# A change to a kernel

A Trainium2 kernel in raw Bass. Each change is traced through the code before it is run; then its result is given, and at the end why.

## The inputs

The reference program's inputs, by name, type and shape:

~~~text
x: float32 [6250, 256]
src: int32 [200000]
dst: int32 [200000]
L0_gnn_W: float32 [256, 256]
L0_gnn_att_src: float32 [4, 64]
L0_gnn_att_dst: float32 [4, 64]
L0_mix_W_qkv: float32 [256, 768]
L0_mix_b_qkv: float32 [768]
L0_mix_W_out: float32 [256, 256]
L0_mix_b_out: float32 [256]
L0_ffn_Wr: float32 [256, 8]
L0_ffn_br: float32 [8]
L0_ffn_W1: float32 [8, 256, 256]
L0_ffn_b1: float32 [8, 256]
L0_ffn_g1: float32 [8, 256]
L0_ffn_be1: float32 [8, 256]
L0_ffn_m1: float32 [8, 256]
L0_ffn_v1: float32 [8, 256]
L0_ffn_W2: float32 [8, 256, 256]
L0_ffn_b2: float32 [8, 256]
L0_ffn_g2: float32 [8, 256]
L0_ffn_be2: float32 [8, 256]
L0_ffn_m2: float32 [8, 256]
L0_ffn_v2: float32 [8, 256]
L0_ffn_Wo: float32 [8, 256, 256]
L0_ffn_bo: float32 [8, 256]
~~~

## The kernel

This version passes the check below. Parts that the changes do not touch are left out, as marked.

~~~python
from contextlib import ExitStack
import numpy as np
import concourse.bass as bass
from concourse import mybir
ALU = mybir.AluOpType
ACT = mybir.ActivationFunctionType
AX = mybir.AxisListType.X
F32 = mybir.dt.float32
BF16 = mybir.dt.bfloat16
I32 = mybir.dt.int32
I16 = mybir.dt.int16
P = 128
N, D = 6250, 256
HEADS, HD = 4, 64
NB = -(-N // P)
NPAD = NB * P
EDGES = 200000
CH = 4
GE = CH * P
NG = -(-EDGES // GE)
NX = NB - 1
SV = 8
NS = -(-(NG + NX) // SV)
NVT = 448
VT = NVT // P + 1
NGP = NG + 1
IT = -(-NGP * CH // P)
LROWS = NVT
ROWS = max(NGP, IT * P * P // GE)
RING, PACE = 16, 2
XB, PB = 3, 4
NODST = 7000
BIG = 1.0e34
HC = HD + 1
RW = HEADS * HC
TW = RW + HEADS
AW = RW + 2 * HEADS
MW = 2 * D + 2
E, LN_EPS, BN_EPS, DIV_EPS, NORM_EPS = 8, 1e-5, 1e-3, 1e-7, 1e-12
IB = 7
NI = NB // IB
IN_ = IB * P
HN = IN_ // 2
SLOPE = 0.2
ONE = 1
KP = -(-NB // 2)
PRE = 4
FIN = KP - PRE
C_ID, C_IOTA, C_VALID, C_BOUND, C_THR, C_W = 0, P, 2 * P, 2 * P + NB, 2 * P + NB + 1, 2 * P + NB + 2
def bc(ap, axis, n):
    a = ap.unsqueeze(axis)
    shape = list(a.shape)
    shape[axis] = n
    return a.to_broadcast(shape)
def settle(eng, sem):
    eng.sem_inc(sem, 1)
class Mem:
# ... lines 58 to 60 left out
    def sb(self, name, shape, dt=F32):
        return self.ctx.enter_context(self.nc.sbuf_tensor(name, shape, dt))
    def ps(self, name, shape, dt=F32):
        return self.ctx.enter_context(self.nc.psum_tensor(name, shape, dt))
    def sem(self, name):
        Mem.sems.append(self.nc.alloc_semaphore(name=name))
        return Mem.sems[-1]
# ... lines 68 to 94 left out
def prepare(nc, io, dr, K):
    with ExitStack() as ctx:
        m = Mem(nc, ctx)
        W = Given(m, io, K)
# ... lines 99 to 120 left out
        x7 = [m.sb(f"x7_{q}", [P, IB, D]) for q in range(XB)]
        xt7 = [m.sb(f"xt7_{q}", [P, IB, 2, P]) for q in range(XB)]
        stats = m.sb("stats", [P, IB, 6])
        mv = m.sb("mv", [P, NB, 2])
# ... lines 125 to 134 left out
        consts_in, first_in, srcs_in, stored, table_stored, bq_stored = map(m.sem, (
            "consts_in", "first_in", "srcs_in", "dst_stored", "table_stored", "bq_stored"))
# ... lines 137 to 148 left out
        rows = [min(P, NVT - t * P) for t in range(VT)]
        SB = -(-IT // CH)
# ... lines 151 to 158 left out
            def _(sp):
                def turned(c):
                    sp.dma_start(xt7[c % XB][:].rearrange("p j k n -> p j (k n)"),
                                 io["xt"][whole(c)].rearrange("j p c -> p j c")).then_inc(xt_in[c % XB], 16)
                def plain(c):
                    sp.dma_start(x7[c % XB][:], nodes(io["x"], c * IB, IB)).then_inc(x_in[c % XB], 16)
                sp.dma_start(first_i[:], io["firsts"].partition_broadcast(P)).then_inc(first_in, 16)
                sp.dma_start(K.cst[:], io["cst"]).then_inc(consts_in, 16)
                sp.dma_start(nv[:], io["visits"].partition_broadcast(P)).then_inc(consts_in, 16)
                for c in range(XB):
                    plain(c)
                    turned(c)
                    if c == 1:
                        sp.dma_start(srcs[:], io["src"].rearrange("g e -> (g e)")[0:IT * P * P]
                                     .rearrange("(t p e) -> p t e", p=P, e=P)).then_inc(srcs_in, 16)
                for c in range(XB, NI):
                    sp.wait_ge(stats_d, (c - XB + 1) * IB)
                    plain(c)
                    sp.wait_ge(proj_d, (c - XB + 1) * IB)
                    turned(c)
                    if c == XB:
                        for t in range(VT):
                            sp.wait_ge(rows_in[t], 16)
                            sp.dma_start(dr["dst"][t * P:t * P + rows[t], :], xrows[0:rows[t], t, 0:GE]).then_inc(stored, 16)
                sp.wait_ge(bq_ready, 1)
                sp.dma_start(dr["bq"].rearrange("(o c) -> o c", o=1), bq[0:1, :]).then_inc(bq_stored, 16)
                sp.wait_ge(stored, 16 * VT)
                sp.wait_ge(bq_stored, 16)
                sp.wait_ge(table_stored, 16 * (NI + 1))
            @block.gpsimd
            def _(pool):
                pool.memset(K.acc[:, :, HD:RW:HC], 1.0).then_inc(acc_ones, 1)
                for c in K.later:
                    pool.sem_inc(c, ONE)
                for c, n in K.ahead:
                    pool.sem_inc(c, n)
                pool.wait_ge(gidx_d, 1)
                pool.wait_ge(rows_set, 1)
                settle(pool, ready_p)
                for t in range(VT):
                    pool.indirect_dma_start(xrows[0:rows[t], t, 0:GE], None, io["dst"],
                                            bass.IndirectOffsetOnAxis(ap=gidx[0:rows[t], t:t + 1], axis=0)).then_inc(rows_in[t], 16)
# ... lines 201 to 203 left out
                def rows_of(c, j):
                    b = c * IB + j
                    if j == 0:
                        pe.wait_ge(xt_in[c % XB], 16 * (c // XB) + 16)
                    if b >= PB:
                        pe.wait_ge(rows_d, b - PB + 1)
                    for kh in range(2):
                        mm = pe.matmul(ps_p[b % PB][:, 0:AW], xt7[c % XB][:, j, kh, :], wcat[:, kh, :], start=(kh == 0), stop=(kh == 1))
                    mm.then_inc(proj_d, 1)
# ... lines 213 to 531 left out
ATTEND_COUNTS = """
# ... lines 533 to 538 left out
def attend(nc, io, dr, K):
    with ExitStack() as ctx:
        m = Mem(nc, ctx)
        xg = K.xg
        OCT = 8
# ... lines 544 to 565 left out
        NM = 3 * HEADS + 1
        FF, FM = CH * HEADS * SV, CH * HEADS * SV + SV * NM
# ... lines 568 to 579 left out
        small = m.sb("small_a", [P, 6, IB])
# ... lines 581 to 595 left out
        YV = CH - 1
# ... lines 597 to 620 left out
        assert sum(len(mixes(s)) for s in range(NS)) == NB and mixes(NS - 1)[-1] == NB - 1
        FREE = (NS - 1)
# ... lines 623 to 625 left out
            def _(pool):
                def stage(q, at):
                    pool.tensor_copy(idx[q][:], K.ix[:, at]).then_inc(idx_d, 1)
                def octet(q, o, first, more):
                    pool.wait_ge(idx_d, ONE + o + 1)
                    settle(pool, settled)
                    for u in range(min(OCT, NG - o * OCT)):
                        if u % PACE == 0:
                            free = pool.value_load(K.freed[0:1, bass.ds(o * (OCT // PACE) + u // PACE, 1)],
                                                   min_val=ONE, max_val=ONE + NG + NX)
                            pool.wait_ge(y_d, free)
                            pool.wait_ge(ya_d, free)
                            settle(pool, settled)
                        for j in range(CH):
                            if j == CH - 1 and not (first and u == 0):
                                pool.wait_ge(got[(u - 1) % 2], o * (16 * CH * OCT // 2) + 16 * CH * ((u - 1) // 2 + 1))
                                pool.sem_inc(landed, 1)
                            c = u * CH + j
                            pool.indirect_dma_start(
                                xg[:, q * OCT + u, j, :], None, dr["table"],
                                bass.IndirectOffsetOnAxis(ap=idx[q][:, c:c + 1], axis=0)).then_inc(got[u % 2], 16)
                        if u == OCT // 2 and more:
                            stage(1 - q, bass.ds(o * (OCT * CH) + OCT * CH, OCT * CH))
                stage(0, slice(0, OCT * CH))
                for o in range(NGP // OCT):
                    octet(o % 2, o, o == 0, o + 1 < NGP // OCT)
                pool.wait_ge(got[(NG - 1) % 2], 16 * CH * ((NG + 1) // 2))
                pool.sem_inc(landed, 1)
                for c in K.exp.values():
                    pool.sem_inc(c, ONE)
                pool.sem_inc(K.exp["hidden_done"], 4)
# ... lines 657 to 733 left out
                def turned(p, n):
                    act.wait_ge(ho_d, ONE + n(SV // 2) + (p + 1))
                    act.copy(hot_t[:, 2 * p:2 * p + 2, :].rearrange("p v n -> p (v n)"), ps_o[p % 2][:]).then_inc(ht_d, 1)
# ... lines 737 to 1176 left out
                def bias(p):
                    n = width(p)
                    dve.wait_ge(k_d, ONE + p + 1)
                    bank = first_bank(p) if p < PRE else ps_q
                    for k in range(n):
                        at = bank[:, k * D:(k + 1) * D]
                        biased = dve.scalar_tensor_tensor(at, at, rstd[:, 2 * p + k:2 * p + k + 1], K.bk[:], ALU.mult, ALU.add)
                    biased.then_inc(kb_d, 1)
# ... lines 1185 to 1226 left out
                def split(k, src, n):
                    part = [pair[:, t, k * HEADS:(k + 1) * HEADS, :].rearrange("p h v -> p (h v)") for t in range(3)]
                    rest, done = pair_rest[:, k, :], 8 if k == 0 else 4
                    yield dve.tensor_copy(part[0], src).then_inc(pp_d, 1)
                    dve.wait_ge(pp_d, ONE + n(8) + (done - 3))
                    yield dve.tensor_tensor(rest, src, part[0], ALU.subtract).then_inc(pp_d, 1)
                    dve.wait_ge(pp_d, ONE + n(8) + (done - 2))
                    yield dve.tensor_copy(part[1], rest).then_inc(pp_d, 1)
                    dve.wait_ge(pp_d, ONE + n(8) + (done - 1))
                    yield dve.tensor_tensor(part[2], rest, part[1], ALU.subtract).then_inc(pp_d, 1)
# ... lines 1237 to 1259 left out
EXPERT_COUNTS = """
    node_products node_reads hidden_products hidden_done expert_products expert_added
    q_small1 q_small2 q_small7 q_small8 q_small9 q_root q_small3 q_small4 q_small5 q_small6
    z_based den_done gat_done z_done stats_done_e aggr_done_e var_done_e std_done_e
    rstd_done_e zn_done zt_done lg_done lg_max lg_less lg_exp lg_sum lg_rec wts_done biased settled_e stored
    half_var half_std half_rstd""".split()
def experts(nc, io, dr, K):
    with ExitStack() as ctx:
        m = Mem(nc, ctx)
# ... lines 1269 to 1271 left out
        h1, h2, zt, yb, x7, q7, t7 = K.h1, K.h2, K.zt, K.yb, K.x7, K.q7, K.t7
        bo = m.sb("bo", [P, E, D])
        wts = [m.sb(f"wts{q}", [P, IB, E]) for q in range(2)]
        lg = m.sb("lg", [P, IB, E])
        small = m.sb("small", [P, 10, IB])
        den = m.sb("den", [P, IB, HEADS])
        stats = m.sb("stats_e", [P, IB, 6])
        mv = m.sb("mv_e", [P, IB, 2])
        ps_h = [m.ps(f"ps_h{i}", [P, 512]) for i in range(4)]
        ps_y = [m.ps(f"ps_ye{i}", [P, 512]) for i in range(2)]
        ps_n = [m.ps(f"ps_n{i}", [P, 512]) for i in range(2)]
        w_in = [m.sem(f"experts_in{e}") for e in range(E)]
        bo_in, mix_in, out_d = m.sem("bo_in"), m.sem("mix_in"), m.sem("out_stored")
        S = K.exp
        HALF = (IB + 1) // 2
        NPR = 2 * IB
        HB = 8
        def stages(eng, node, expert):
            for g in range(NI):
                q, more = g % 2, g + 1 < NI
                t = lambda c, g=g: g * c
                for e in range(E):
                    expert(e, q, t)
                    if more and e < 5:
                        node(e, 1 - q, lambda c: t(c) + c, t)
                    if e in (5, 6):
                        node(e, q, t, None)
        with nc.Block() as block:
            @block.sync
            def _(sp):
                def node(k, q, t, before):
                    if k == 0:
                        sp.wait_ge(S["z_done"], ONE + before(IB) + IB)
                        sp.dma_start(t7[:], dr["mix"][t(IN_):t(IN_) + IN_, :].rearrange("(j p) c -> p j c", p=P)).then_inc(mix_in, 16)
                def expert(e, q, t):
                    if e == E - 1:
                        last = t(1) == NI - 1
                        for lo, hi in ((0, HALF), (HALF, IB)) if last else ((0, IB),):
                            sp.wait_ge(S["expert_added"], ONE + t(E * IB) + (E - 1) * IB + hi)
                            sp.dma_start(io["out"][t(IN_) + lo * P:t(IN_) + hi * P, :].rearrange("(j p) c -> p j c", p=P),
                                         yb[q][:, lo:hi, :]).then_inc(out_d, 16)
                        if not last:
                            sp.wait_ge(out_d, t(16) + 16)
                            sp.sem_inc(S["stored"], 1)
                for e in range(E):
                    for dst, name in ((w1, "w1"), (w2, "w2"), (wo, "wo")):
                        sp.dma_start(dst[:, :, e, :], io[name][:, :, e, :]).then_inc(w_in[e], 16)
                    if e == 1:
                        sp.dma_start(bo[:].rearrange("p e d -> p (e d)"),
                                     io["b_o"].rearrange("e d -> (e d)").partition_broadcast(P)).then_inc(bo_in, 16)
                stages(sp, node, expert)
                sp.wait_ge(out_d, 16 * (NI + 1))
            @block.tensor
            def _(pe):
                ident = K.cst[:, C_ID:C_ID + P]
                def node(k, q, t, before):
                    if k not in (3, 4):
                        return
                    for j in range(IB):
                        f = (k - 3) * IB + j
                        bank = ps_n[f % 2]
                        pe.wait_ge(S["node_reads"], ONE + t(NPR) + (f if j == 0 else f - 1))
                        if k == 3:
                            pe.wait_ge(S["zn_done"], ONE + t(IB) + (j + 1))
                            for kh in range(2):
                                mm = pe.transpose(bank[:, kh * P:(kh + 1) * P], x7[:, j, kh * P:(kh + 1) * P], ident)
                        else:
                            for kh in range(2):
                                mm = pe.matmul(bank[:, 0:E], zt[q][:, kh, j * P:(j + 1) * P], K.wr[:, kh, :], start=(kh == 0), stop=(kh == 1))
                        mm.then_inc(S["node_products"], 1)
                def turns(q, t, lo, hi):
                    for j in range(lo, hi):
                        pe.wait_ge(S["node_reads"], ONE + t(NPR) + (j if j == 0 else j - 1))
                        pe.wait_ge(S["zn_done"], ONE + t(IB) + (j + 1))
                        for kh in range(2):
                            mm = pe.transpose(ps_n[j % 2][:, kh * P:(kh + 1) * P], x7[:, j, kh * P:(kh + 1) * P], ident)
                        mm.then_inc(S["node_products"], 1)
                def expert(e, q, t):
                    first = e == 0 and t(1) == 0
                    if first:
                        turns(q, t, 0, HALF)
                    elif e == 0:
                        pe.wait_ge(S["node_reads"], ONE + t(NPR) + NPR)
                    pe.wait_ge(w_in[e], 48)
                    done = t(E * HB) + (e * HB)
                    for layer in range(2):
                        wl, src = ((w1, zt[q]), (w2, h1))[layer]
                        for half in range(2):
                            if first and layer == 0:
                                if half == 1:
                                    turns(q, t, HALF, IB)
                                pe.wait_ge(S["node_reads"], ONE + (IB if half else HALF))
                            for mh in range(2):
                                g = layer * 4 + half * 2 + mh
                                pe.wait_ge(S["hidden_done"], ONE + done + (g + 1))
                                if layer == 1 and mh == 0:
                                    pe.wait_ge(S["hidden_done"], ONE + done + (4 + half * 2 + 2))
                                for kh in range(2):
                                    mm = pe.matmul(ps_h[g % 4][:, 0:HN], wl[:, kh, e, mh * P:(mh + 1) * P],
                                                   src[:, kh, half * HN:(half + 1) * HN], start=(kh == 0), stop=(kh == 1))
                                mm.then_inc(S["hidden_products"], 1)
                    if first:
                        node(4, q, t, None)
                    for j in range(IB):
                        if j in (0, HN // P):
                            pe.wait_ge(S["hidden_done"], ONE + done + (4 + 6 + (2 if j else 0)))
                        pe.wait_ge(S["expert_added"], ONE + t(E * IB) + (e * IB + max(j - 1, 0)))
                        for kh in range(2):
                            mm = pe.matmul(ps_y[j % 2][:, 0:D], h2[:, kh, j * P:(j + 1) * P], wo[:, kh, e, :],
                                           start=(kh == 0), stop=(kh == 1))
                        mm.then_inc(S["expert_products"], 1)
                stages(pe, node, expert)
            @block.scalar
            def _(act):
                def product(k, j, t):
                    act.wait_ge(S["node_products"], ONE + t(NPR) + ((k - 3) * IB + j + 1))
                def node(k, q, t, before):
                    if k == 0:
                        act.wait_ge(mix_in, t(16))
                        act.activation(small[:, 2, :].unsqueeze(2), t7[:, :, D + 1:D + 2], ACT.Sqrt).then_inc(S["q_root"], 1)
                    elif k == 3:
                        act.wait_ge(S["var_done_e"], ONE + t(1))
                        act.activation(small[:, 9, :], small[:, 8, :], ACT.Sqrt).then_inc(S["std_done_e"], 1)
                        turned(q, t, 0, IB)
                    elif k == 4:
                        act.wait_ge(S["lg_less"], ONE + t(1) + 1)
                        act.activation(lg[:], lg[:], ACT.Exp).then_inc(S["lg_exp"], 1)
                def turned(q, t, lo, hi):
                    for j in range(lo, hi):
                        product(3, j, t)
                        act.copy(zt[q][:, :, j * P:(j + 1) * P], ps_n[j % 2][:, 0:D].rearrange("p (k n) -> p k n", n=P)).then_inc(S["node_reads"], 1)
                def expert(e, q, t):
                    done = t(E * HB) + (e * HB)
                    first = e == 0 and t(1) == 0
                    if first:
                        for k, at in enumerate((slice(0, HALF), slice(HALF, IB))):
                            act.wait_ge(S["half_var"], ONE + k + 1)
                            act.activation(small[:, 9, at], small[:, 8, at], ACT.Sqrt).then_inc(S["half_std"], 1)
                            if k == 0:
                                turned(q, t, 0, HALF)
                    for layer in range(2):
                        for half in range(2):
                            if first and layer == 0 and half == 1:
                                turned(q, t, HALF, IB)
                            for mh in range(2):
                                g = layer * 4 + half * 2 + mh
                                act.wait_ge(S["hidden_products"], ONE + done + (g + 1))
                                c = 2 * e + mh
                                act.activation((h1, h2)[layer][:, mh, half * HN:(half + 1) * HN], ps_h[g % 4][:, 0:HN],
                                               ACT.Relu, bias=K.bnb[:, layer, c:c + 1], scale=K.bns[:, layer, c:c + 1])\
                                   .then_inc(S["hidden_done"], 1)
                    if first:
                        node(4, q, t, None)
                stages(act, node, expert)
            @block.vector
            def _(dve):
                def product(k, j, t):
                    dve.wait_ge(S["node_products"], ONE + t(NPR) + ((k - 3) * IB + j + 1))
                def bank(k, j):
                    return ps_n[((k - 3) * IB + j) % 2]
                def step(name, t, ins):
                    ins.then_inc(S[name], 1)
                    dve.wait_ge(S[name], ONE + t(1) + (0 if name.startswith("q_small") or name == "rstd_done_e" else 1))
                def gat(j, t):
                    dve.tensor_tensor(q7[:, j, :].rearrange("p (h c) -> p h c", c=HD),
                                      K.acc[:, t(IB) + j, 0:RW].rearrange("p (h c) -> p h c", c=HC)[:, :, 0:HD],
                                      bc(den[:, j, :], 2, HD), ALU.mult).then_inc(S["gat_done"], 1)
                def shares(t):
                    at = slice(t(IB), t(IB) + IB)
                    step("den_done", t, dve.reciprocal(den[:].unsqueeze(3), K.acc[:, at, 0:RW].rearrange("p j (h c) -> p j h c", c=HC)[:, :, :, HD:HC]))
                def first_nodes(q, t):
                    shares(t)
                    def half_var(k, lo, hi):
                        dve.wait_ge(S["stats_done_e"], ONE + hi)
                        for j in range(lo, hi):
                            dve.bn_aggr(mv[:, j, :], stats[:, j, :]).then_inc(S["aggr_done_e"], 1)
                        dve.wait_ge(S["aggr_done_e"], ONE + hi)
                        dve.tensor_scalar(small[:, 8, lo:hi].unsqueeze(2), mv[:, lo:hi, 1:2], LN_EPS, None, ALU.add).then_inc(S["half_var"], 1)
                    def half_norm(k, lo, hi):
                        dve.wait_ge(S["half_std"], ONE + k + 1)
                        dve.reciprocal(small[:, 9, lo:hi], small[:, 9, lo:hi]).then_inc(S["half_rstd"], 1)
                        dve.wait_ge(S["half_rstd"], ONE + k + 1)
                        for j in range(lo, hi):
                            dve.tensor_scalar(x7[:, j, :], yb[q][:, j, :], mv[:, j, 0:1], small[:, 9, j:j + 1],
                                              ALU.subtract, ALU.mult).then_inc(S["zn_done"], 1)
                    for j in range(IB):
                        gat(j, t)
                        dve.wait_ge(S["gat_done"], ONE + j + 1)
                        dve.scalar_tensor_tensor(yb[q][:, j, :], q7[:, j, :], 0.0, yb[q][:, j, :], ALU.max, ALU.add).then_inc(S["z_done"], 1)
                        dve.wait_ge(S["z_done"], ONE + j + 1)
                        dve.bn_stats(stats[:, j, :], yb[q][:, j, :]).then_inc(S["stats_done_e"], 1)
                        if j == HALF - 1:
                            half_var(0, 0, HALF)
                        if j == HALF:
                            half_norm(0, 0, HALF)
                    half_var(1, HALF, IB)
                    half_norm(1, HALF, IB)
                def node(k, q, t, before):
# ... lines 1470 to 1479 left out
                        step("q_small4", t, dve.tensor_scalar(small[:, 6, :], small[:, 5, :], NORM_EPS, None, ALU.max))
                        step("q_small5", t, dve.reciprocal(small[:, 7, :], small[:, 6, :]))
                        step("q_small6", t, dve.tensor_tensor(small[:, 5, :], small[:, 7, :], small[:, 4, :], ALU.mult))
                    elif k in (1, 2):
                        if k == 1:
                            dve.wait_ge(S["stored"], ONE + before(1))
                            shares(t)
                        for j in range(HALF) if k == 1 else range(HALF, IB):
                            dve.scalar_tensor_tensor(yb[q][:, j, :], t7[:, j, 0:D], small[:, 5, j:j + 1], t7[:, j, D + 2:MW],
                                                     ALU.mult, ALU.add).then_inc(S["z_based"], 1)
                            gat(j, t)
                            dve.wait_ge(S["z_based"], ONE + t(IB) - IB + (j + 1))
                            dve.wait_ge(S["gat_done"], ONE + t(IB) + (j + 1))
                            dve.scalar_tensor_tensor(yb[q][:, j, :], q7[:, j, :], 0.0, yb[q][:, j, :], ALU.max, ALU.add).then_inc(S["z_done"], 1)
                            if j > 0:
                                dve.bn_stats(stats[:, j - 1, :], yb[q][:, j - 1, :]).then_inc(S["stats_done_e"], 1)
                        if k == 1:
                            return
                        dve.wait_ge(S["z_done"], ONE + t(IB) + IB)
                        dve.bn_stats(stats[:, IB - 1, :], yb[q][:, IB - 1, :]).then_inc(S["stats_done_e"], 1)
                        dve.wait_ge(S["stats_done_e"], ONE + t(IB) + IB)
                        settle(dve, S["settled_e"])
                        for j in range(IB):
                            dve.bn_aggr(mv[:, j, :], stats[:, j, :]).then_inc(S["aggr_done_e"], 1)
                        dve.wait_ge(S["aggr_done_e"], ONE + t(IB) + IB)
                        dve.tensor_scalar(small[:, 8, :].unsqueeze(2), mv[:, :, 1:2], LN_EPS, None, ALU.add).then_inc(S["var_done_e"], 1)
                    elif k == 3:
                        dve.wait_ge(S["std_done_e"], ONE + t(1))
                        step("rstd_done_e", t, dve.reciprocal(small[:, 9, :], small[:, 9, :]))
                        dve.wait_ge(S["node_products"], ONE + before(NPR) + IB)
                        for j in range(IB):
                            dve.tensor_scalar(x7[:, j, :], yb[q][:, j, :], mv[:, j, 0:1], small[:, 9, j:j + 1],
                                              ALU.subtract, ALU.mult).then_inc(S["zn_done"], 1)
                    elif k == 4:
                        for j in range(IB):
                            product(k, j, t)
                            dve.tensor_tensor(lg[:, j, :], bank(k, j)[:, 0:E], K.br[:], ALU.add).then_inc(S["node_reads"], 1)
                        dve.wait_ge(S["node_reads"], ONE + t(NPR) + (k - 2) * IB)
                        step("lg_max", t, dve.tensor_reduce(small[:, 3, :], lg[:], AX, ALU.max))
                        dve.tensor_tensor(lg[:], lg[:], bc(small[:, 3, :], 2, E), ALU.subtract).then_inc(S["lg_less"], 1)
                        dve.wait_ge(S["lg_exp"], ONE + t(1) + 1)
                        step("lg_sum", t, dve.tensor_reduce(small[:, 4, :], lg[:], AX, ALU.add))
                        step("lg_rec", t, dve.reciprocal(small[:, 6, :], small[:, 4, :]))
                        dve.tensor_tensor(wts[q][:], lg[:], bc(small[:, 6, :], 2, E), ALU.mult).then_inc(S["wts_done"], 1)
                    elif k in (5, 6):
                        if k == 5:
                            dve.wait_ge(bo_in, 16)
                            dve.wait_ge(S["wts_done"], ONE + t(1) + 1)
                        dve.wait_ge(S["expert_added"], ONE + t(E * IB) + (k + 1) * IB)
                        for e in range(E // 2) if k == 5 else range(E // 2, E):
                            dve.wait_ge(S["biased"], ONE + t(E * IB) + e * IB)
                            for j in range(IB):
                                dve.scalar_tensor_tensor(yb[q][:, j, :], bo[:, e, :], wts[q][:, j, e:e + 1], yb[q][:, j, :],
                                                         ALU.mult, ALU.add).then_inc(S["biased"], 1)
                def expert(e, q, t):
                    if e == 0 and t(1) == 0:
                        first_nodes(q, t)
                        node(4, q, t, None)
                    if e == 0:
                        dve.wait_ge(S["z_done"], ONE + t(IB) + IB)
                        dve.wait_ge(S["wts_done"], ONE + t(1) + 1)
                    elif e > 5:
                        dve.wait_ge(S["biased"], ONE + t(E * IB) + (e - 5) * (E // 2) * IB)
                    dve.wait_ge(S["expert_added"], ONE + t(E * IB) + e * IB)
                    for j in range(IB):
                        dve.wait_ge(S["expert_products"], ONE + t(E * IB) + (e * IB + j + 1))
                        dve.scalar_tensor_tensor(yb[q][:, j, :], ps_y[j % 2][:, 0:D], wts[q][:, j, e:e + 1], yb[q][:, j, :],
                                                 ALU.mult, ALU.add).then_inc(S["expert_added"], 1)
                stages(dve, node, expert)
def graph_layer(nc, io):
    with ExitStack() as ctx:
        m = Mem(nc, ctx)
        Mem.sems = []
        dr = {"dst": nc.dram_tensor("list_dst", [LROWS, GE], I32).ap(),
              "table": nc.dram_tensor("edge_table", [NPAD, TW], F32).ap(),
              "bq": nc.dram_tensor("bq_row", [D], F32).ap(),
              "mix": nc.dram_tensor("mix_rows", [NPAD, MW], F32).ap()}
        class K:
            cst = m.sb("cst", [P, C_W])
            cstb = m.sb("cstb", [P, 2 * P], BF16)
            acc = m.sb("acc", [P, NB, AW])
            wq, wvo = (m.sb(n, [P, 2, D]) for n in ("wq", "wvo"))
            kvw = m.sb("kvw", [P, 2, D + 1])
            cb = m.sb("cb", [P, D])
            rs = m.sb("rs", [P, 2, NB])
            bns, bnb = (m.sb(n, [P, 2, 2 * E]) for n in ("bns", "bnb"))
            wr, br = m.sb("wr", [P, 2, E]), m.sb("br", [P, E])
        K.att = {n: m.count(n) for n in ["settled_a", "settled_act"] + ATTEND_COUNTS}
        K.mix_out = m.sem("mix_out")
        K.later = m.counts
        K.ahead = ((K.mix_out, 16), (K.att["dst_scaled"], 1))
        Mem.sems = []
        with ExitStack() as lists:
            ml = Mem(nc, lists)
            tables = ml.sb("tables", [P, 3, NVT * CH], BF16)
            K.rel, K.last = tables[:, 0, :], tables[:, 1, :]
            K.brk = tables[:, 2, :].rearrange("p (s h v) -> p s h v", h=HEADS, v=SV)
            K.ix = ml.sb("ix", [P, IT * P], I16)
            K.blk, K.slot = ml.sb("blk", [1, NVT // 4], I32), ml.sb("slot", [1, NVT // 4], I32)
            K.need = ml.sb("need", [1, NVT], I32)
            K.freed = ml.sb("freed", [1, NGP // PACE], I32)
            K.wk, K.bk, K.bvw = ml.sb("wk", [P, 2, D]), ml.sb("bk", [P, D]), ml.sb("bvw", [P, D])
            prepare(nc, io, dr, K)
            Mem.clear(nc)
            K.exp = {n: m.sem("s_" + n) for n in EXPERT_COUNTS}
            K.xg = ml.sb("xg", [P, RING, CH, TW])
            ring = K.xg[:].rearrange("p r j c -> p (r j c)")
            top = RING * CH * TW
            def room(at, size, form, **sizes):
                return ring[:, at:at + size].rearrange(form, **sizes)
            K.t7 = room(top - IB * MW, IB * MW, "p (j c) -> p j c", c=MW)
            K.x7 = room(top - IB * (MW + D), IB * D, "p (j c) -> p j c", c=D)
            K.yb = [room(top - IB * (MW + 2 * D), IB * D, "p (j c) -> p j c", c=D), room(0, IB * D, "p (j c) -> p j c", c=D)]
            K.q7 = room(IB * D, IB * D, "p (j c) -> p j c", c=D)
            K.zt = [room((2 + q) * IB * D, 2 * IN_, "p (k n) -> p k n", n=IN_) for q in range(2)]
            K.h2 = room(4 * IB * D, 2 * IN_, "p (k n) -> p k n", n=IN_)
            K.h1 = tables[:].rearrange("p k c -> p (k c)")[:, 0:4 * IN_].bitcast(F32).rearrange("p (k n) -> p k n", n=IN_)
            assert 5 * IB * D <= top - IB * (MW + 2 * D) and top // 2 <= top - IB * (MW + 2 * D)
            attend(nc, io, dr, K)
            experts(nc, io, dr, K)
def kernel(**inputs):
# ... lines 1601 to 1603 left out
    def rows(w):
        return np.ascontiguousarray(w.reshape(2, P, -1).transpose(1, 0, 2))
    def expert_rows(w):
        return np.ascontiguousarray(w.reshape(E, 2, P, D).transpose(2, 1, 0, 3))
    def channels(v):
        return v.reshape(E, 2, P).transpose(2, 0, 1).reshape(P, 2 * E)
# ... lines 1610 to 1622 left out
    given = {
# ... lines 1624 to 1626 left out
        "w_qkv": rows(a["L0_mix_W_qkv"]), "b_qkv": a["L0_mix_b_qkv"],
        "bv_col": np.ascontiguousarray(a["L0_mix_b_qkv"][2 * D:].reshape(2, P).T),
        "w_out": rows(a["L0_mix_W_out"]), "b_out": a["L0_mix_b_out"],
        "w_r": rows(a["L0_ffn_Wr"]), "b_r": a["L0_ffn_br"], "b_o": a["L0_ffn_bo"],
        "w1": expert_rows(a["L0_ffn_W1"]), "w2": expert_rows(a["L0_ffn_W2"]), "wo": expert_rows(a["L0_ffn_Wo"]),
        "bn": np.stack([channels(f[n + i]) for n in ("b", "g", "be", "m", "v") for i in "12"], axis=1),
    }
    nc = bacc.Bacc("TRN2", target_bir_lowering=False, num_devices=1)
    io = {k: nc.dram_tensor(f"in_{k}", v.shape, mybir.dt.from_np(v.dtype), kind="ExternalInput").ap()
          for k, v in given.items()}
    io["out"] = nc.dram_tensor("out_x", (NPAD, D), F32, kind="ExternalOutput").ap()
# ... lines 1638 to 1641 left out
~~~

## The check

Each version is built for the chip and then run in the instruction-level simulator with its race detector on. The run must end, and the outputs must be finite and agree with the reference within bounds. A version can fail by a data race, a semaphore race, a deadlock, NaN or inf, wrong values, a read of memory that it has not written, or a refusal by the build. The simulator fills memory that was never written with NaN and refuses most reads of bytes that still belong to an earlier tile.

## Change 1, to the kernel above

~~~diff
--- before.py
+++ after.py
@@ -1262,7 +1262,7 @@
     q_small1 q_small2 q_small7 q_small8 q_small9 q_root q_small3 q_small4 q_small5 q_small6
     z_based den_done gat_done z_done stats_done_e aggr_done_e var_done_e std_done_e
     rstd_done_e zn_done zt_done lg_done lg_max lg_less lg_exp lg_sum lg_rec wts_done biased settled_e stored
-    half_var half_std half_rstd""".split()
+    half_var half_std half_rstd logits turned""".split()
 def experts(nc, io, dr, K):
     with ExitStack() as ctx:
         m = Mem(nc, ctx)
@@ -1282,20 +1282,30 @@
         ps_n = [m.ps(f"ps_n{i}", [P, 512]) for i in range(2)]
         w_in = [m.sem(f"experts_in{e}") for e in range(E)]
         bo_in, mix_in, out_d = m.sem("bo_in"), m.sem("mix_in"), m.sem("out_stored")
+        wr_in, blocks_in = m.sem("router_rows_in"), m.sem("blocks_in")
+        QD = P // 4
+        zr = q7.rearrange("p j c -> p (j c)")
+        zr_at = zr.rearrange("p (k i c) -> p k i c", i=4, c=QD)
+        x7_at = x7.rearrange("p k j (i c) -> p (k j) i c", c=QD)
         S = K.exp
         HALF = (IB + 1) // 2
         NPR = 2 * IB
         HB = 8
+        FIRST_BIAS = {1: (0,), 3: (1,), 4: (2,), 5: (3,), 6: (4, 5, 6, 7)}
+        LATER_BIAS = {1: (3,), 5: (4,), 6: (5, 6, 7)}
+        EARLY = 3
+        def biases(g, e):
+            return (FIRST_BIAS if g == 0 else LATER_BIAS).get(e, ())
+        def biased_before(g, e):
+            return (EARLY if g else 0) + sum(len(biases(g, k)) for k in range(e))
         def stages(eng, node, expert):
             for g in range(NI):
                 q, more = g % 2, g + 1 < NI
                 t = lambda c, g=g: g * c
                 for e in range(E):
                     expert(e, q, t)
-                    if more and e < 5:
+                    if more:
                         node(e, 1 - q, lambda c: t(c) + c, t)
-                    if e in (5, 6):
-                        node(e, q, t, None)
         with nc.Block() as block:
             @block.sync
             def _(sp):
@@ -1303,6 +1313,11 @@
                     if k == 0:
                         sp.wait_ge(S["z_done"], ONE + before(IB) + IB)
                         sp.dma_start(t7[:], dr["mix"][t(IN_):t(IN_) + IN_, :].rearrange("(j p) c -> p j c", p=P)).then_inc(mix_in, 16)
+                    elif k == 2:
+                        sp.wait_ge(S["zn_done"], ONE + t(IB) + IB)
+                        for i in range(4):
+                            for d in range(4):
+                                sp.dma_start(zr_at[d * QD:(d + 1) * QD, :, i, :], x7_at[i * QD:(i + 1) * QD, :, d, :]).then_inc(blocks_in, 16)
                 def expert(e, q, t):
                     if e == E - 1:
                         last = t(1) == NI - 1
@@ -1319,39 +1334,34 @@
                     if e == 1:
                         sp.dma_start(bo[:].rearrange("p e d -> p (e d)"),
                                      io["b_o"].rearrange("e d -> (e d)").partition_broadcast(P)).then_inc(bo_in, 16)
+                for e in range(E):
+                    sp.dma_start(K.wrt[e], io["w_rt"][e].partition_broadcast(P)).then_inc(wr_in, 16)
                 stages(sp, node, expert)
                 sp.wait_ge(out_d, 16 * (NI + 1))
             @block.tensor
             def _(pe):
                 ident = K.cst[:, C_ID:C_ID + P]
                 def node(k, q, t, before):
-                    if k not in (3, 4):
-                        return
+                    pass
+                def router(q):
                     for j in range(IB):
-                        f = (k - 3) * IB + j
-                        bank = ps_n[f % 2]
-                        pe.wait_ge(S["node_reads"], ONE + t(NPR) + (f if j == 0 else f - 1))
-                        if k == 3:
-                            pe.wait_ge(S["zn_done"], ONE + t(IB) + (j + 1))
-                            for kh in range(2):
-                                mm = pe.transpose(bank[:, kh * P:(kh + 1) * P], x7[:, j, kh * P:(kh + 1) * P], ident)
-                        else:
-                            for kh in range(2):
-                                mm = pe.matmul(bank[:, 0:E], zt[q][:, kh, j * P:(j + 1) * P], K.wr[:, kh, :], start=(kh == 0), stop=(kh == 1))
+                        pe.wait_ge(S["node_reads"], ONE + (IB + j if j == 0 else IB + j - 1))
+                        for kh in range(2):
+                            mm = pe.matmul(ps_n[(IB + j) % 2][:, 0:E], zt[q][:, kh, j * P:(j + 1) * P], K.wr[:, kh, :], start=(kh == 0), stop=(kh == 1))
                         mm.then_inc(S["node_products"], 1)
                 def turns(q, t, lo, hi):
                     for j in range(lo, hi):
                         pe.wait_ge(S["node_reads"], ONE + t(NPR) + (j if j == 0 else j - 1))
                         pe.wait_ge(S["zn_done"], ONE + t(IB) + (j + 1))
                         for kh in range(2):
-                            mm = pe.transpose(ps_n[j % 2][:, kh * P:(kh + 1) * P], x7[:, j, kh * P:(kh + 1) * P], ident)
+                            mm = pe.transpose(ps_n[j % 2][:, kh * P:(kh + 1) * P], x7[:, kh, j, :], ident)
                         mm.then_inc(S["node_products"], 1)
                 def expert(e, q, t):
                     first = e == 0 and t(1) == 0
                     if first:
                         turns(q, t, 0, HALF)
                     elif e == 0:
-                        pe.wait_ge(S["node_reads"], ONE + t(NPR) + NPR)
+                        pe.wait_ge(S["turned"], ONE + t(1))
                     pe.wait_ge(w_in[e], 48)
                     done = t(E * HB) + (e * HB)
                     for layer in range(2):
@@ -1371,7 +1381,7 @@
                                                    src[:, kh, half * HN:(half + 1) * HN], start=(kh == 0), stop=(kh == 1))
                                 mm.then_inc(S["hidden_products"], 1)
                     if first:
-                        node(4, q, t, None)
+                        router(q)
                     for j in range(IB):
                         if j in (0, HN // P):
                             pe.wait_ge(S["hidden_done"], ONE + done + (4 + 6 + (2 if j else 0)))
@@ -1389,11 +1399,10 @@
                     if k == 0:
                         act.wait_ge(mix_in, t(16))
                         act.activation(small[:, 2, :].unsqueeze(2), t7[:, :, D + 1:D + 2], ACT.Sqrt).then_inc(S["q_root"], 1)
-                    elif k == 3:
+                    elif k == 2:
                         act.wait_ge(S["var_done_e"], ONE + t(1))
                         act.activation(small[:, 9, :], small[:, 8, :], ACT.Sqrt).then_inc(S["std_done_e"], 1)
-                        turned(q, t, 0, IB)
-                    elif k == 4:
+                    elif k == 6:
                         act.wait_ge(S["lg_less"], ONE + t(1) + 1)
                         act.activation(lg[:], lg[:], ACT.Exp).then_inc(S["lg_exp"], 1)
                 def turned(q, t, lo, hi):
@@ -1421,14 +1430,10 @@
                                                ACT.Relu, bias=K.bnb[:, layer, c:c + 1], scale=K.bns[:, layer, c:c + 1])\
                                    .then_inc(S["hidden_done"], 1)
                     if first:
-                        node(4, q, t, None)
+                        node(6, q, t, None)
                 stages(act, node, expert)
             @block.vector
             def _(dve):
-                def product(k, j, t):
-                    dve.wait_ge(S["node_products"], ONE + t(NPR) + ((k - 3) * IB + j + 1))
-                def bank(k, j):
-                    return ps_n[((k - 3) * IB + j) % 2]
                 def step(name, t, ins):
                     ins.then_inc(S[name], 1)
                     dve.wait_ge(S[name], ONE + t(1) + (0 if name.startswith("q_small") or name == "rstd_done_e" else 1))
@@ -1452,7 +1457,7 @@
                         dve.reciprocal(small[:, 9, lo:hi], small[:, 9, lo:hi]).then_inc(S["half_rstd"], 1)
                         dve.wait_ge(S["half_rstd"], ONE + k + 1)
                         for j in range(lo, hi):
-                            dve.tensor_scalar(x7[:, j, :], yb[q][:, j, :], mv[:, j, 0:1], small[:, 9, j:j + 1],
+                            dve.tensor_scalar(x7[:, :, j, :], yb[q][:, j, :].rearrange("p (k c) -> p k c", c=P), mv[:, j, 0:1], small[:, 9, j:j + 1],
                                               ALU.subtract, ALU.mult).then_inc(S["zn_done"], 1)
                     for j in range(IB):
                         gat(j, t)
@@ -1480,21 +1485,11 @@
                         step("q_small4", t, dve.tensor_scalar(small[:, 6, :], small[:, 5, :], NORM_EPS, None, ALU.max))
                         step("q_small5", t, dve.reciprocal(small[:, 7, :], small[:, 6, :]))
                         step("q_small6", t, dve.tensor_tensor(small[:, 5, :], small[:, 7, :], small[:, 4, :], ALU.mult))
-                    elif k in (1, 2):
-                        if k == 1:
-                            dve.wait_ge(S["stored"], ONE + before(1))
-                            shares(t)
-                        for j in range(HALF) if k == 1 else range(HALF, IB):
-                            dve.scalar_tensor_tensor(yb[q][:, j, :], t7[:, j, 0:D], small[:, 5, j:j + 1], t7[:, j, D + 2:MW],
-                                                     ALU.mult, ALU.add).then_inc(S["z_based"], 1)
-                            gat(j, t)
-                            dve.wait_ge(S["z_based"], ONE + t(IB) - IB + (j + 1))
-                            dve.wait_ge(S["gat_done"], ONE + t(IB) + (j + 1))
-                            dve.scalar_tensor_tensor(yb[q][:, j, :], q7[:, j, :], 0.0, yb[q][:, j, :], ALU.max, ALU.add).then_inc(S["z_done"], 1)
-                            if j > 0:
-                                dve.bn_stats(stats[:, j - 1, :], yb[q][:, j - 1, :]).then_inc(S["stats_done_e"], 1)
-                        if k == 1:
-                            return
+                        dve.wait_ge(S["stored"], ONE + before(1))
+                        shares(t)
+                        rows_of(q, t, 0, HALF)
+                    elif k == 1:
+                        rows_of(q, t, HALF, IB)
                         dve.wait_ge(S["z_done"], ONE + t(IB) + IB)
                         dve.bn_stats(stats[:, IB - 1, :], yb[q][:, IB - 1, :]).then_inc(S["stats_done_e"], 1)
                         dve.wait_ge(S["stats_done_e"], ONE + t(IB) + IB)
@@ -1503,48 +1498,89 @@
                             dve.bn_aggr(mv[:, j, :], stats[:, j, :]).then_inc(S["aggr_done_e"], 1)
                         dve.wait_ge(S["aggr_done_e"], ONE + t(IB) + IB)
                         dve.tensor_scalar(small[:, 8, :].unsqueeze(2), mv[:, :, 1:2], LN_EPS, None, ALU.add).then_inc(S["var_done_e"], 1)
-                    elif k == 3:
+                    elif k == 2:
                         dve.wait_ge(S["std_done_e"], ONE + t(1))
                         step("rstd_done_e", t, dve.reciprocal(small[:, 9, :], small[:, 9, :]))
-                        dve.wait_ge(S["node_products"], ONE + before(NPR) + IB)
+                        dve.wait_ge(S["node_products"], ONE + NPR)
                         for j in range(IB):
-                            dve.tensor_scalar(x7[:, j, :], yb[q][:, j, :], mv[:, j, 0:1], small[:, 9, j:j + 1],
+                            dve.tensor_scalar(x7[:, :, j, :], yb[q][:, j, :].rearrange("p (k c) -> p k c", c=P), mv[:, j, 0:1], small[:, 9, j:j + 1],
                                               ALU.subtract, ALU.mult).then_inc(S["zn_done"], 1)
-                    elif k == 4:
-                        for j in range(IB):
-                            product(k, j, t)
-                            dve.tensor_tensor(lg[:, j, :], bank(k, j)[:, 0:E], K.br[:], ALU.add).then_inc(S["node_reads"], 1)
-                        dve.wait_ge(S["node_reads"], ONE + t(NPR) + (k - 2) * IB)
-                        step("lg_max", t, dve.tensor_reduce(small[:, 3, :], lg[:], AX, ALU.max))
-                        dve.tensor_tensor(lg[:], lg[:], bc(small[:, 3, :], 2, E), ALU.subtract).then_inc(S["lg_less"], 1)
-                        dve.wait_ge(S["lg_exp"], ONE + t(1) + 1)
-                        step("lg_sum", t, dve.tensor_reduce(small[:, 4, :], lg[:], AX, ALU.add))
-                        step("lg_rec", t, dve.reciprocal(small[:, 6, :], small[:, 4, :]))
-                        dve.tensor_tensor(wts[q][:], lg[:], bc(small[:, 6, :], 2, E), ALU.mult).then_inc(S["wts_done"], 1)
-                    elif k in (5, 6):
-                        if k == 5:
-                            dve.wait_ge(bo_in, 16)
-                            dve.wait_ge(S["wts_done"], ONE + t(1) + 1)
-                        dve.wait_ge(S["expert_added"], ONE + t(E * IB) + (k + 1) * IB)
-                        for e in range(E // 2) if k == 5 else range(E // 2, E):
-                            dve.wait_ge(S["biased"], ONE + t(E * IB) + e * IB)
-                            for j in range(IB):
-                                dve.scalar_tensor_tensor(yb[q][:, j, :], bo[:, e, :], wts[q][:, j, e:e + 1], yb[q][:, j, :],
-                                                         ALU.mult, ALU.add).then_inc(S["biased"], 1)
+                        dve.wait_ge(wr_in, 16 * E)
+                        dve.wait_ge(S["zn_done"], ONE + t(IB) + IB)
+                        logits(t, 0, 2)
+                    elif k in (3, 4):
+                        logits(t, 2 * k - 4, 2 * k - 2)
+                    elif k == 5:
+                        logits(t, IB - 1, IB)
+                        dve.wait_ge(S["logits"], ONE + (t(1) - 1) * (E * IB + 1) + E * IB)
+                        dve.tensor_tensor(lg[:], lg[:], bc(K.br[:], 1, IB), ALU.add).then_inc(S["logits"], 1)
+                        dve.wait_ge(S["logits"], ONE + (t(1) - 1) * (E * IB + 1) + E * IB + 1)
+                        less_max(t)
+                        dve.wait_ge(blocks_in, 256 * t(1))
+                        dve.transpose(zt[q].rearrange("p k n -> p (k n)"), zr).then_inc(S["turned"], 1)
+                    elif k == 6:
+                        weights(q, t)
+                    elif k == 7:
+                        dve.wait_ge(S["wts_done"], ONE + t(1) + 1)
+                        for b in range(EARLY):
+                            bias(b, q, t)
+                def rows_of(q, t, lo, hi):
+                    for j in range(lo, hi):
+                        dve.scalar_tensor_tensor(yb[q][:, j, :], t7[:, j, 0:D], small[:, 5, j:j + 1], t7[:, j, D + 2:MW],
+                                                 ALU.mult, ALU.add).then_inc(S["z_based"], 1)
+                        gat(j, t)
+                        dve.wait_ge(S["z_based"], ONE + t(IB) - IB + (j + 1))
+                        dve.wait_ge(S["gat_done"], ONE + t(IB) + (j + 1))
+                        dve.scalar_tensor_tensor(yb[q][:, j, :], q7[:, j, :], 0.0, yb[q][:, j, :], ALU.max, ALU.add).then_inc(S["z_done"], 1)
+                        if j > 0:
+                            dve.bn_stats(stats[:, j - 1, :], yb[q][:, j - 1, :]).then_inc(S["stats_done_e"], 1)
+                def logits(t, lo, hi):
+                    for j in range(lo, hi):
+                        for e in range(E):
+                            k = j * E + e
+                            if k >= 4:
+                                dve.wait_ge(S["logits"], ONE + (t(1) - 1) * (E * IB + 1) + k - 3)
+                            dve.scalar_tensor_tensor(ps_n[k % 2][:, k // 2 % 2 * D:(k // 2 % 2 + 1) * D].rearrange("p (k c) -> p k c", c=P),
+                                                     x7[:, :, j, :], 1.0, K.wrt[e].rearrange("p (k c) -> p k c", c=P), ALU.mult, ALU.mult,
+                                                     accum_out=lg[:, j, e:e + 1]).then_inc(S["logits"], 1)
+                def less_max(t):
+                    step("lg_max", t, dve.tensor_reduce(small[:, 3, :], lg[:], AX, ALU.max))
+                    dve.tensor_tensor(lg[:], lg[:], bc(small[:, 3, :], 2, E), ALU.subtract).then_inc(S["lg_less"], 1)
+                def weights(q, t):
+                    dve.wait_ge(S["lg_exp"], ONE + t(1) + 1)
+                    step("lg_sum", t, dve.tensor_reduce(small[:, 4, :], lg[:], AX, ALU.add))
+                    step("lg_rec", t, dve.reciprocal(small[:, 6, :], small[:, 4, :]))
+                    dve.tensor_tensor(wts[q][:], lg[:], bc(small[:, 6, :], 2, E), ALU.mult).then_inc(S["wts_done"], 1)
+                def first_weights(q, t):
+                    for j in range(IB):
+                        dve.wait_ge(S["node_products"], ONE + IB + j + 1)
+                        dve.tensor_tensor(lg[:, j, :], ps_n[(IB + j) % 2][:, 0:E], K.br[:], ALU.add).then_inc(S["node_reads"], 1)
+                    dve.wait_ge(S["node_reads"], ONE + 2 * IB)
+                    less_max(t)
+                    weights(q, t)
+                def bias(b, q, t):
+                    dve.wait_ge(bo_in, 16)
+                    dve.wait_ge(S["biased"], ONE + t(E * IB) + b * IB)
+                    for j in range(IB):
+                        dve.scalar_tensor_tensor(yb[q][:, j, :], bo[:, b, :], wts[q][:, j, b:b + 1], yb[q][:, j, :],
+                                                 ALU.mult, ALU.add).then_inc(S["biased"], 1)
                 def expert(e, q, t):
                     if e == 0 and t(1) == 0:
                         first_nodes(q, t)
-                        node(4, q, t, None)
+                        first_weights(q, t)
                     if e == 0:
                         dve.wait_ge(S["z_done"], ONE + t(IB) + IB)
                         dve.wait_ge(S["wts_done"], ONE + t(1) + 1)
-                    elif e > 5:
-                        dve.wait_ge(S["biased"], ONE + t(E * IB) + (e - 5) * (E // 2) * IB)
+                    dve.wait_ge(S["biased"], ONE + t(E * IB) + biased_before(t(1), e) * IB)
                     dve.wait_ge(S["expert_added"], ONE + t(E * IB) + e * IB)
                     for j in range(IB):
                         dve.wait_ge(S["expert_products"], ONE + t(E * IB) + (e * IB + j + 1))
                         dve.scalar_tensor_tensor(yb[q][:, j, :], ps_y[j % 2][:, 0:D], wts[q][:, j, e:e + 1], yb[q][:, j, :],
                                                  ALU.mult, ALU.add).then_inc(S["expert_added"], 1)
+                    if biases(t(1), e):
+                        dve.wait_ge(S["expert_added"], ONE + t(E * IB) + (e + 1) * IB)
+                    for b in biases(t(1), e):
+                        bias(b, q, t)
                 stages(dve, node, expert)
 def graph_layer(nc, io):
     with ExitStack() as ctx:
@@ -1588,11 +1624,12 @@
             def room(at, size, form, **sizes):
                 return ring[:, at:at + size].rearrange(form, **sizes)
             K.t7 = room(top - IB * MW, IB * MW, "p (j c) -> p j c", c=MW)
-            K.x7 = room(top - IB * (MW + D), IB * D, "p (j c) -> p j c", c=D)
+            K.x7 = room(top - IB * (MW + D), IB * D, "p (k j c) -> p k j c", k=2, c=P)
             K.yb = [room(top - IB * (MW + 2 * D), IB * D, "p (j c) -> p j c", c=D), room(0, IB * D, "p (j c) -> p j c", c=D)]
             K.q7 = room(IB * D, IB * D, "p (j c) -> p j c", c=D)
             K.zt = [room((2 + q) * IB * D, 2 * IN_, "p (k n) -> p k n", n=IN_) for q in range(2)]
             K.h2 = room(4 * IB * D, 2 * IN_, "p (k n) -> p k n", n=IN_)
+            K.wrt = [w[:, k, :] for w in (K.wq, K.wvo, K.wk) for k in range(2)] + [K.bk[:], K.bvw[:]]
             K.h1 = tables[:].rearrange("p k c -> p (k c)")[:, 0:4 * IN_].bitcast(F32).rearrange("p (k n) -> p k n", n=IN_)
             assert 5 * IB * D <= top - IB * (MW + 2 * D) and top // 2 <= top - IB * (MW + 2 * D)
             attend(nc, io, dr, K)
@@ -1627,7 +1664,7 @@
         "w_qkv": rows(a["L0_mix_W_qkv"]), "b_qkv": a["L0_mix_b_qkv"],
         "bv_col": np.ascontiguousarray(a["L0_mix_b_qkv"][2 * D:].reshape(2, P).T),
         "w_out": rows(a["L0_mix_W_out"]), "b_out": a["L0_mix_b_out"],
-        "w_r": rows(a["L0_ffn_Wr"]), "b_r": a["L0_ffn_br"], "b_o": a["L0_ffn_bo"],
+        "w_r": rows(a["L0_ffn_Wr"]), "w_rt": np.ascontiguousarray(a["L0_ffn_Wr"].T), "b_r": a["L0_ffn_br"], "b_o": a["L0_ffn_bo"],
         "w1": expert_rows(a["L0_ffn_W1"]), "w2": expert_rows(a["L0_ffn_W2"]), "wo": expert_rows(a["L0_ffn_Wo"]),
         "bn": np.stack([channels(f[n + i]) for n in ("b", "g", "be", "m", "v") for i in "12"], axis=1),
     }
~~~

### Trace

**Step 1, the hunks.**
- Counters `logits` and `turned` join `EXPERT_COUNTS`; semaphores `wr_in` and `blocks_in` are added.
- Views `zr`/`zr_at` over `q7`, and `x7_at` over `x7`, now `[P,2,7,128]`. Bias schedules `FIRST_BIAS`, `LATER_BIAS`, `EARLY`.
- `stages`: `node` runs for e = 0..7 on the next group; the same-group call at 5 and 6 goes.
- Sync: 16 SBUF-to-SBUF block DMAs at k = 2, and 8 broadcast loads into `K.wrt`.
- PE: later-group transposes and router matmuls go; `router` serves group 0; expert 0 waits on `turned`.
- ACT: the root moves to k = 2, `Exp` to k = 6; later-group `zt` copies go.
- DVE: k = 0..7 rearranged; logits as multiplies with `accum_out`, scratch in `ps_n`; a `dve.transpose` into `zt`; biases spread out.
- `K.wrt` reuses `wq`, `wvo`, `wk`, `bk`, `bvw`; the host adds `w_rt`.

**Step 2, shapes of the reuse.** `zr` is `[128,1792]`; `zr_at` is `[128,14,4,32]`. `x7_at` merges (k j) with strides 896 and 128, so it is also `[128,14,4,32]`. Each DMA moves `[32,14,32]` both sides, partitions in dim 0 only, which is the form the Trainium skill's SBUF page allows. `K.wrt` has 3·2+2 = 8 rows of `[P,256]`; `w_rt[e]` is 256 long. `K.x7` keeps 1792 floats, so no space grows.

**Step 3, does the transpose give the old `zt`?** Block DMA: `zr[32d+b, kj, 32i+a] = x7[32i+b, kj, 32d+a]`. The VectorE transpose works within 32x32 blocks (the Trainium skill's VectorE page), so `zt[32d+a, kj, 32i+b]` gets `zr[32d+b, kj, 32i+a]`, that is `x7[32i+b, kj, 32d+a]`: channel in the partition, node along the row. With kj = 7k+j, the column in half k is 128j + node, what the old copy wrote. The values agree.

**Step 4, who orders `q7`?** `gat` writes it and z reads it. Sync waits `zn_done` at `ONE + t(IB) + IB`; group 1 needs ONE+14, group 0 having given 7. Zn follows var, which follows `stats_done_e` and `z_done`, so every read of `q7` is over. DVE waits `blocks_in >= 256 * t(1)`: 16 DMAs times 16 for group 1, 1536 for group 6. These are full totals, and the next 16 are issued only after a later zn. The next `gat` overwrites `zr` after the transpose: between them DVE waits `expert_products` of the next group, whose PE waited `turned`. Ordered.

**Step 5, `x7`.** Zn in group 1 waits `node_products >= ONE + NPR`: 7 turns plus 7 router products, so PE's reads are complete. In group 2 zn follows group 1's `blocks_in` wait and final `logits` wait. Reads by logits and by DMA both wait all seven `zn_done`. In group 0 `turns` reads `x7[:, kh, j, :]`, matching the new write shape `[P,2,128]`. No gap.

**Step 6, `zt`.** The transpose for group g+1 writes `zt[(g+1)%2]`, last read by PE in group g-1. DVE has by then seen `expert_products` of group g, and PE finishes matmuls in program order. PE in group g waits `turned >= ONE + g`; one increment per later group gives g. The removed `node_reads` wait had guarded ACT's copies, which no longer exist there.

**Step 7, logits counter.** Per group: 56 products plus one add, 57. Group 1: k = 4 waits ONE+1, product 0, which used the same quarter (`k%2`, `k//2%2`); k = 55 waits ONE+52, product 51. Pieces j 0-1, 2-3, 4-5, 6 run at k = 2, 3, 4, 5, covering 7. The add waits ONE+56, `less_max` ONE+57. Group 2 starts from 57: `(t(1) - 1) * 57`. All increments come from one in-order engine.

**Step 8, can `ps_n` collide?** Its group 0 readers and writers are PE, ACT and DVE. `first_weights` waits `node_reads >= ONE + 14`, covering ACT's 7 copies, and all router products. Afterwards only DVE touches it. The output is fp32 in PSUM and both tensor inputs are SBUF at partition 0, so no quadrant fault. Scratch offsets reach 512 floats, one bank.

**Step 9, is `accum_out` a sum, and legal?** The output is a `[P,1]` column of `lg`. The Trainium skill speaks of ops that also write out their accumulator but does not say which reduction a `scalar_tensor_tensor` with `mult, mult` performs. If it were a product the router would be wrong. Nothing printed contradicts a sum, so this stays as risk. The fp32 `transpose` on `[128,1792]` is likewise not contradicted.

**Step 10, `K.wrt` overwrite.** `bk`, `wk` and others are read in `attend`, for example `K.bk[:]` in `bias`. Sync loads over them with no wait at the head of the next `nc.Block()`. Existing loads such as `bo`, allocated after `attend`'s ExitStack frees its memory, also start there unguarded, which fits blocks being ordered, though it is not proof. The owners live in `lists`, open through `experts`. No printed expert code reads the old weights. DVE waits `wr_in >= 128`, the full eight.

**Step 11, biases.** Group 0: experts 1, 3, 4, 5, 6 emit 0, 1, 2, 3, 4-7. Before expert 7, `biased_before(0,7)` = 8. Node 7 adds biases 0-2 of group 1 at ONE+56+7b, after group 0's 56. Group 1: expert 0 waits 3·7 more, expert 1 emits 3, expert 5 emits 4, expert 6 emits 5-7; expert 7 waits 8·7. Each bias follows an `expert_added` wait or, in node 7, `wts_done` with zn and stats long retired. Every bias is in before expert 7, whose adds release the output.

**Step 12, a cycle?** ACT at k = 2 waits `var_done_e`, which DVE gives at k = 1 after expert 1; ACT had passed expert 1. DVE k = 2 waits ACT's root, after ACT's expert 2. DVE k = 5 waits sync's k = 2, which waits only zn. ACT k = 6 waits `lg_less` from DVE k = 5. `stored`, moved to k = 0, needs g outputs, and sync gives the g-th before its k = 0 in group g. In group 0 `node(6, ...)` waits `lg_less >= ONE + 1` from `first_weights`, which waits `router` products, issued after PE's hidden layers. ACT has finished those activations by then. No cycle.

**Step 13, `lg` and `small`.** `Exp` rewrites `lg` between `lg_less` and `lg_exp`. Next logits come after `wts_done`, waited in expert 0. `small` rows 4, 6 and 7 are shared with `q_small*`, which run after that same wait. Lines 1470 to 1479 are partly left out; nothing rests on them.

**Step 14, forecast.** No fault was found. The riskiest access is sync's block DMA into `q7` and the transpose from it, closed by `dve.wait_ge(blocks_in, 256 * t(1))` and sync's `zn_done` wait. Residual risk lies in `accum_out`'s reduction, then operand checks of the builder and the unguarded `K.wrt` load. The version is expected to pass.

Verdict before the run: it passes the check (chance of passing: 77 in 100).

### Result

The version passed the check. It also gave the right result on a Trainium2 chip.

## Why change 1 passed

A near version failed with a data race:

~~~text
RaceCondition: Single-core race (core 0)
WRITE(ps_n0) without proper synchronization with prior op WRITE(ps_n0) which is DVE instruction #4885, but this WRITE is only synchronized with DVE instructions through #4884.
[cut]
~~~

From that version to this one:

~~~diff
--- before.py
+++ after.py
@@ -1508,9 +1508,9 @@
                         dve.wait_ge(wr_in, 16 * E)
                         dve.wait_ge(S["zn_done"], ONE + t(IB) + IB)
-                        logits(0, 2)
+                        logits(t, 0, 2)
                     elif k in (3, 4):
-                        logits(2 * k - 4, 2 * k - 2)
+                        logits(t, 2 * k - 4, 2 * k - 2)
                     elif k == 5:
-                        logits(IB - 1, IB)
+                        logits(t, IB - 1, IB)
                         dve.wait_ge(S["logits"], ONE + (t(1) - 1) * (E * IB + 1) + E * IB)
                         dve.tensor_tensor(lg[:], lg[:], bc(K.br[:], 1, IB), ALU.add).then_inc(S["logits"], 1)
@@ -1535,9 +1535,12 @@
                         if j > 0:
                             dve.bn_stats(stats[:, j - 1, :], yb[q][:, j - 1, :]).then_inc(S["stats_done_e"], 1)
-                def logits(lo, hi):
+                def logits(t, lo, hi):
                     for j in range(lo, hi):
                         for e in range(E):
-                            dve.scalar_tensor_tensor(ps_n[0][:, 0:D].rearrange("p (k c) -> p k c", c=P), x7[:, :, j, :], 1.0,
-                                                     K.wrt[e].rearrange("p (k c) -> p k c", c=P), ALU.mult, ALU.mult,
+                            k = j * E + e
+                            if k >= 4:
+                                dve.wait_ge(S["logits"], ONE + (t(1) - 1) * (E * IB + 1) + k - 3)
+                            dve.scalar_tensor_tensor(ps_n[k % 2][:, k // 2 % 2 * D:(k // 2 % 2 + 1) * D].rearrange("p (k c) -> p k c", c=P),
+                                                     x7[:, :, j, :], 1.0, K.wrt[e].rearrange("p (k c) -> p k c", c=P), ALU.mult, ALU.mult,
                                                      accum_out=lg[:, j, e:e + 1]).then_inc(S["logits"], 1)
                 def less_max(t):
~~~

The easiest place to break is the scratch output of `logits`, whose values nobody reads; only `accum_out` matters. Each `scalar_tensor_tensor` must still write somewhere. The passing version rotates four places: `ps_n[k % 2]` with half `k // 2 % 2`. From the fifth product it waits `ONE + (t(1) - 1) * (E * IB + 1) + k - 3`. Product k waits for k-3 completions, so product k-4, the last writer of its place, is done: k = 4 waits 1, k = 55 waits 52. The next group's first four products are covered by the wait for all 56 before the bias add. The base steps by 57, because that add also counts.

The near version wrote every product to `ps_n[0][:, 0:D]` with no wait between the products of one `logits` call. Its message names two unordered writes to `ps_n0`, the earlier DVE #4885, with ordering only through #4884. The later id is not printed; likely it is the next product, and #4884 an instruction already covered by a wait. The rule comes from the message: issue order on VectorE does not order two overlapping writes. The Trainium skill says the DRAIN does not make a same-engine read-after-write safe; it does not measure this write-after-write. Whether the near version harms a chip is not run.

The trace in hindsight. The forecast was right. Step 7 decided it: it matched k = 4 with product 0 and k = 55 with product 51 on the same quarter, which is the reuse the near version left unordered. Step 14 ranked the block DMA as riskiest instead.

Step 10 is false in "The owners live in `lists`": `wq` and `wvo` come from `m.sb` in `K`; only `wk`, `bk` and `bvw` come from `ml`. Step 13 is false in "rows 4, 6 and 7 are shared": the printed softmax uses rows 3, 4 and 6; row 7 appears only in the `q_small` steps. Step 13 also calls lines 1470 to 1479 "partly left out"; none of them is printed. None of this changes the outcome.

The result settles the doubts of steps 9 and 10: `accum_out` gives a usable sum, the fp32 transpose is accepted, and the `K.wrt` load raises no race. Step 10's block ordering was a guess.

To carry over. When a reduction on VectorE writes a throwaway output, treat that output as a buffer: check that each reuse of its bytes waits for the completion of the last write there, across the group boundary too.
